# A change to a kernel

A Trainium2 kernel in raw Bass. Each change is traced through the code before it is run; then its result is given, and at the end why.

## The inputs

From the reference program:

~~~python
kernel_name = 'mk_audio_tower_d1_tok_audfeat512_r4_9cf363'
~~~

The reference program's inputs, by name, type and shape:

~~~text
x: float32 [64, 750, 2]
L0_tok_W: float32 [256, 128]
L0_tok_b: float32 [128]
L0_tok_gamma: float32 [128]
L0_tok_beta: float32 [128]
L0_attn_in_proj_w: float32 [384, 128]
L0_attn_in_proj_b: float32 [384]
L0_attn_out_proj_w: float32 [128, 128]
L0_attn_out_proj_b: float32 [128]
L0_attn_t: float32 [8]
L0_ffn_router_w: float32 [16, 128]
L0_ffn_gate_w: float32 [16, 128, 256]
L0_ffn_up_w: float32 [16, 128, 256]
L0_ffn_down_w: float32 [16, 256, 128]
~~~

## The kernel

This version passes the check below. Parts that the changes do not touch are left out, as marked.

~~~python
from contextlib import ExitStack
import numpy as np
import concourse.bass as bass
from concourse import mybir
F32 = mybir.dt.float32
U32 = mybir.dt.uint32
I32 = mybir.dt.int32
ALU = mybir.AluOpType
ACT = mybir.ActivationFunctionType
AX_X = mybir.AxisListType.X
P = 128
B = 64
S = 10
T = S // 2
D = 128
H = 8
DH = D // H
E = 16
F = 256
TOPK = 2
TOK = B * S
CHUNKS = S + 1
WROW = 2 * F + F
MAXB = TOK // P
NOV = (TOK * TOPK - E) // P
BLK = E + 1
ROWS = E * TOK
ROW = D + 2
NBUF = 4
FILL = 10
EPS_TOK = 1e-3
EPS_LN = 1e-5
FAR = -1e30
C_ID = 0
C_TRI = C_ID + P
C_ONE = C_TRI + P
C_HEAD = C_ONE + P
C_IOTA = C_HEAD + (2 * S - 1) * H
C_EBASE = C_IOTA + E
C_PAR = C_EBASE + E
C_DIST = C_PAR + P
C_HALF = C_DIST + T * S
C_THR = C_HALF + T
C_BLK = C_THR + MAXB - 1
C_DST = C_BLK + NOV
C_WQKV = C_DST + TOPK * T
C_WOUT = C_WQKV + 3 * D
C_WROUTE = C_WOUT + D
C_BQKV = C_WROUTE + E
C_END = C_BQKV + 3
# ... lines 51 to 68 left out
def audio_tower(nc, first, rows_d, gb, t_head, table, expert_w, out):
    with ExitStack() as ctx:
        def sb(name, shape, dt=F32):
            return ctx.enter_context(nc.sbuf_tensor(name, shape, dt))
        def sem(name):
            return ctx.enter_context(nc.semaphore(name))
        ps = ctx.enter_context(nc.psum_tensor("ps", [P, 8, 512], F32))
# ... lines 76 to 85 left out
        stats = sb("stats", [P, T, 6])
        mv = sb("mv", [P, T, 2])
        mve = sb("mve", [P, T])
        rstd = sb("rstd", [P, T])
        nmr = sb("nmr", [P, T])
# ... lines 91 to 99 left out
        bias = sb("bias", [2, T, S * H])
        prod = sb("prod", [P, T, S * P])
        sT = sb("sT", [S * H, T, P])
        mx = sb("mx", [P, 2, H])
        sc = sb("sc", [P, 2, S * H])
# ... lines 105 to 112 left out
        h2 = sb("h2", [P, T, D])
        pay = sb("pay", [P, TOPK, T, ROW])
# ... lines 115 to 124 left out
        slotf = sb("slotf", [P, T, TOPK])
        slot = sb("slot", [P, T, TOPK], U32)
        ovm = sb("ovm", [1, E, MAXB - 1])
        nov = sb("nov", [1, E])
# ... lines 129 to 137 left out
        blank = sb("blank", [P, FILL, ROW])
        xs = sb("xs", [P, NBUF, ROW])
        meta = sb("meta", [P, BLK + NOV, 2])
        xsT = sb("xsT", [P, NBUF, P])
        sg = sb("sg", [P, NBUF, F])
        hid = sb("hid", [P, 2, F])
        hidT = sb("hidT", [P, 2, 2, P])
        ys = sb("ys", [P, NBUF, D])
        yi = sb("yi", [P, NBUF], U32)
        yb = sb("yb", [P, T, TOPK, D])
        acc = sb("acc", [P, T, D])
        fin = sb("fin", [P, T, D])
        disp = nc.dram_tensor("disp", [ROWS, ROW], F32).ap()
        ybuf = nc.dram_tensor("ybuf", [TOPK * TOK, D], F32).ap()
        in_first = sem("in_first")
        in_rows = sem("in_rows")
        in_ln = sem("in_ln")
        in_head = sem("in_head")
        in_table = sem("in_table")
# ... lines 157 to 159 left out
        ones_set = sem("ones_set")
# ... lines 161 to 176 left out
        v_ready = sem("v_ready")
# ... lines 178 to 182 left out
        scores_ps = sem("scores_ps")
        sub_ready = sem("sub_ready")
        exp_ready = sem("exp_ready")
        pn_ready = sem("pn_ready")
        pv_ready = sem("pv_ready")
# ... lines 188 to 190 left out
        a_ps = sem("a_ps")
        pl = sem("pl")
        stats_ready = sem("stats_ready")
        nmr_ready = sem("nmr_ready")
        x2_ready = sem("x2_ready")
        h2_ready = sem("h2_ready")
# ... lines 197 to 222 left out
        over_done = sem("over_done")
        yb_in = [sem(f"yb_in{n}") for n in range(2)]
        fin_ready = sem("fin_ready")
        s_out = sem("s_out")
        ident = cst[:, C_ID:C_ID + P]
        outW = cst[:, C_WOUT:C_WOUT + D]
        routeW = cst[:, C_WROUTE:C_WROUTE + E]
        SCORES = (0, 4, 5, 6, 7)
        HEADS, ROUTE = 1, 2
        VALUES = 5
        IDLE = 7
        DISPATCHED = (0, 0, 1, 2, 5, 8, TOPK * T)
        EARLY = 2
        GATE, ROWS_T, HID_T, RESULT = (0, 1, 3, 4), 5, 6, (7, 2)
        FIRST_ROWS = (5, 6, 7)
        HALVES = ((0, 3), (3, T))
        def products(engine, i, a=0, b=S):
            return engine.tensor_tensor(
                prod[:, i, a * P:b * P].rearrange("p (k r b) -> p k r b", k=b - a, r=2),
                qT[:, i * P:(i + 1) * P].rearrange("p (r b) -> p r b", r=2).unsqueeze(1)
                .broadcast_to([P, b - a, 2, B]),
                kT[:, a * B:b * B].rearrange("p (k b) -> p k b", k=b - a).unsqueeze(2)
                .broadcast_to([P, b - a, 2, B]), ALU.mult)
        def weighted_values(engine, i):
            return engine.tensor_tensor(
                prodv[:, i % 2, :].rearrange("p (n d) -> p n d", d=DH),
                v[:, :].rearrange("p (n d) -> p n d", d=DH),
                pn[:, i % 2, :].unsqueeze(2).broadcast_to([P, S * H, DH]), ALU.mult)
        def twice(t):
            return (xnT[:, 2 * t:2 * t + 2, :, :],
                    ps[:, t, P:2 * P].rearrange("p (r b) -> p r b", r=2).unsqueeze(2).broadcast_to([P, 2, 2, B]))
        def stream_ps(t):
            return ps[:, SCORES[t], 3 * P:3 * P + D]
        block = ctx.enter_context(nc.Block())
        @block.sync
        def _(sp):
            sp.dma_start(xw[:, :], first).then_inc(in_first, 16)
            sp.dma_start(headT[:, :], t_head.partition_broadcast(2)).then_inc(in_head, 16)
            sp.wait_ge(s_blank, 2)
            sp.wait_ge(in_table, 16)
            sp.dma_start(disp.rearrange("(p n r) c -> p n (r c)", p=P, r=FILL),
                         blank[:, :, :].rearrange("p r c -> p (r c)").unsqueeze(1)
                         .broadcast_to([P, ROWS // P // FILL, FILL * ROW])).then_inc(s_filled, 16)
            for g in range(0, E, NBUF):
                sp.dma_start(expW[:, g * WROW:(g + NBUF) * WROW],
                             expert_w[:, g * WROW:(g + NBUF) * WROW]).then_inc(in_expert, 16)
            sp.wait_ge(s_disp, 16 * T * TOPK)
            for u in range(NBUF):
                sp.dma_start(xs[:, u, :], disp[u * TOK:u * TOK + P, :]).then_inc(xs_in[u], 16)
            with sp.Fori(1, E // NBUF) as g:
                for u in range(NBUF):
                    row = sp.snap((g * NBUF + u) * TOK)
                    sp.wait_ge(xs_used, g * NBUF + (u - NBUF + 1))
                    sp.dma_start(xs[:, u, :], disp[bass.ds(row, P), :]).then_inc(xs_in[u], 16)
            sp.wait_ge(ctl_ready, 1)
            n_over = sp.value_load(ctl[0:1, 0:1], min_val=0, max_val=NOV)
            row = sp.value_load(ctl[0:1, 1 + NOV:2 + NOV], min_val=0, max_val=ROWS // P - 1) * P
            sp.wait_ge(xs_used, E - NBUF + 1)
            sp.dma_start(xs[:, 0, :], disp[bass.ds(row, P), :]).then_inc(xs_in[0], 16)
            with sp.If(n_over > 1):
                with sp.Fori(1, NOV) as i:
                    with sp.If(i < n_over):
                        row = sp.snap(sp.value_load(ctl[0:1, bass.ds(i + (1 + NOV), 1)],
                                                    min_val=0, max_val=ROWS // P - 1) * P)
                        sp.wait_ge(y_ready, i + E)
                        sp.dma_start(xs[:, 0, :], disp[bass.ds(row, P), :]).then_inc(xs_over, 16)
                        sp.wait_ge(y_over, i * 16)
                        sp.sem_inc(over_done, 1)
            for u in range(NBUF):
                sp.wait_ge(y_out[u], 16 * (E // NBUF + (u == 0)))
            yv = ybuf.rearrange("(t j p) c -> p t j c", j=TOPK, p=P)
            for n, (a, b) in enumerate(HALVES):
                sp.dma_start(yb[:, a:b, :, :], yv[:, a:b, :, :]).then_inc(yb_in[n], 16)
            ov = out.rearrange("b (t r) d -> r b t d", r=2)
            for n, (a, b) in enumerate(HALVES):
                sp.wait_ge(fin_ready, n + 1)
                sp.dma_start(ov[0][:, a:b, :], fin[0:B, a:b, :]).then_inc(s_out, 16)
            sp.wait_ge(s_out, 16 * 4)
        @block.gpsimd
        def _(pool):
            nc.gpsimd.memset(blank[:, :, :], 0.0).then_inc(s_blank, 1)
            pool.wait_ge(s_blank, 1)
            nc.gpsimd.memset(blank[:, :, D:D + 1], float(4 * TOPK * TOK)).then_inc(s_blank, 1)
            pool.wait_ge(in_table, 16)
            def power(n, a, b):
                pool.wait_ge(var_ready, n)
                nc.gpsimd.tensor_tensor(rstd[:, a:b], mve[:, a:b], cst[:, C_HALF + a:C_HALF + b],
                                        ALU.pow).then_inc(rstd_ready, 1)
            for n in range(4):
                power(1 + n, *HALVES[n % 2])
            pool.wait_ge(in_ln, 16)
            pool.wait_ge(h_ready, 2)
            nc.gpsimd.tensor_tensor(hb[:, :, :], h[:, :, :], gbo[:, 2, :].unsqueeze(1).broadcast_to([P, T, D]),
                                    ALU.add).then_inc(hb_ready, 1)
            pool.wait_ge(k_ready, 1)
            pool.wait_ge(q_ready, 1)
            for i in range(EARLY, T):
                products(nc.gpsimd, i).then_inc(prod_ready, 1)
            def weigh(i):
                pool.wait_ge(v_ready, 1)
                pool.wait_ge(pn_ready, i + 1)
                weighted_values(nc.gpsimd, i).then_inc(pv_ready, 1)
            weigh(1)
            def dispatch(t, j):
                if t == 0 and j == 0:
                    pool.wait_ge(s_filled, 16)
                pool.wait_ge(slot_ready, t + 1)
                pool.wait_ge(x2_ready, TOPK * t + j + 1)
                nc.gpsimd.indirect_dma_start(
                    out=disp, out_offset=bass.IndirectOffsetOnAxis(ap=slot[:, t, j:j + 1], axis=0),
                    in_=pay[:, j, t, :], in_offset=None).then_inc(s_disp, 16)
            def scale_and_shift(t):
                pool.wait_ge(stats_ready, t + 1)
                nc.gpsimd.tensor_scalar(mve[:, t:t + 1], mv[:, t, 1:2], EPS_LN, None, ALU.add).then_inc(pl, 1)
                pool.wait_ge(pl, 3 * t + 1)
                nc.gpsimd.tensor_tensor(rstd[:, t:t + 1], mve[:, t:t + 1], cst[:, C_HALF + t:C_HALF + t + 1],
                                        ALU.pow).then_inc(pl, 1)
                pool.wait_ge(pl, 3 * t + 2)
                nc.gpsimd.tensor_scalar(nmr[:, t:t + 1], mv[:, t, 0:1], rstd[:, t:t + 1], -1.0,
                                        ALU.mult, ALU.mult).then_inc(pl, 1)
                pool.wait_ge(pl, 3 * t + 3)
                pool.sem_inc(nmr_ready, 1)
            for j in range(1, T + 2):
                if j <= T:
                    scale_and_shift(j - 1)
                if j + 1 < T:
                    weigh(j + 1)
                for n in range(DISPATCHED[j - 1], DISPATCHED[j]):
                    dispatch(n // TOPK, n % TOPK)
            def scatter(u, done):
                nc.gpsimd.indirect_dma_start(
                    out=ybuf, out_offset=bass.IndirectOffsetOnAxis(ap=yi[:, u:u + 1], axis=0),
                    in_=ys[:, u, :], in_offset=None, bounds_check=TOPK * TOK - 1,
                    oob_is_err=False).then_inc(done, 16)
            with pool.Fori(0, E // NBUF) as g:
                for u in range(NBUF):
                    pool.wait_ge(y_ready, g * NBUF + (u + 1))
                    pool.sem_inc(y_taken, 1)
                    scatter(u, y_out[u])
# ... lines 362 to 371 left out
        def _(act):
            act.wait_ge(tokB_clear, 1)
            act.dma_start(tokB[0:1, :], rows_d).then_inc(in_rows, 16)
            act.dma_start(gbo[:, :, :].rearrange("p a d -> p (a d)"), gb.partition_broadcast(P)).then_inc(in_ln, 16)
            act.dma_start(cst[:, :], table).then_inc(in_table, 16)
            act.wait_ge(ones_set, 1)
            nc.scalar.activation(actw[:, :], ones[0:1, 0:1], ACT.Exp)
            act.wait_ge(in_table, 16)
            for t in range(0, T, 2):
                act.wait_ge(xnT_ps, t + 1)
                nc.scalar.copy(*twice(t)).then_inc(xnT_even, 1)
            act.wait_ge(qk_ps, 1)
            nc.scalar.activation(kT[:, :], ps[:, 0:2, :].rearrange("p a b -> p (a b)")[:, 0:TOK],
                                 ACT.Identity, bias=cst[:, C_BQKV + 1:C_BQKV + 2]).then_inc(k_ready, 1)
            act.wait_ge(v_ps, 1)
            nc.scalar.copy(v[:, :], ps[:, VALUES:VALUES + 3, :].rearrange("p a b -> p (a b)")[:, 0:S * D]
                           ).then_inc(v_ready, 1)
            def exponent(i):
                act.wait_ge(sub_ready, i + 1)
                nc.scalar.activation(ex[:, i % 2, :], sc[:, i % 2, :], ACT.Exp).then_inc(exp_ready, 1)
            def take_scores(i):
                act.wait_ge(sT_ps, i + 1)
                nc.scalar.copy(sT[:, i, :], ps[0:S * H, SCORES[i], P:2 * P]).then_inc(sT_ready, 1)
            take_scores(0)
            exponent(0)
            take_scores(1)
            for j in range(T + 1):
                t = j - 1
                if j + 1 < T:
                    exponent(j + 1)
                if j + 2 < T:
                    take_scores(j + 2)
                if j >= 1:
                    act.wait_ge(nmr_ready, t + 1)
                    for n in range(TOPK):
                        nc.scalar.activation(pay[:, n, t, 0:D], stream_ps(t), ACT.Identity,
                                             bias=nmr[:, t:t + 1], scale=rstd[:, t:t + 1]).then_inc(x2_ready, 1)
                    nc.scalar.copy(h2[:, t, :], stream_ps(t)).then_inc(h2_ready, 1)
                    act.wait_ge(x2T_ps, t + 1)
                    nc.scalar.copy(x2T[:, t, :], ps[:, ROUTE, 0:P]).then_inc(x2T_ready, 1)
                if j < T:
                    act.wait_ge(o_ps, j + 1)
                    nc.scalar.activation(oT[:, j, :], ps[:, HEADS, 0:P], ACT.Identity,
                                         bias=cst[:, C_BQKV + 2:C_BQKV + 3]).then_inc(oT_ready, 1)
                if j >= 1:
                    act.wait_ge(top_ready, t + 1)
                    nc.scalar.activation(ed[:, t:t + 1], top[:, t, 0:1], ACT.Exp, bias=top[:, t, 1:2],
                                         scale=-1.0).then_inc(ed_ready, 1)
            nc.scalar.activation(actw[:, :], ones[0:1, 0:1], ACT.Silu)
            def take_rows(b, src, e, bank=ROWS_T):
                act.wait_ge(xsT_ps, e + 1)
                nc.scalar.copy(xsT[:, b, :], ps[:, bank, 0:P]).then_inc(xsT_ready, 1)
                nc.scalar.copy(meta[:, bass.ds(e, 1), :].rearrange("p a c -> p (a c)"),
                               xs[:, src, D:ROW]).then_inc(xs_used, 1)
            def silu(b, e):
                act.wait_ge(g_ps, e + 1)
                nc.scalar.activation(sg[:, b, :], ps[:, GATE[b], 0:F], ACT.Silu).then_inc(sg_ready, 1)
            AHEAD = 3
            for e in range(AHEAD):
                take_rows(e, e, e, FIRST_ROWS[e])
            with act.Fori(0, E // NBUF - 1) as g:
                for u in range(NBUF):
                    silu(u, g * NBUF + u)
                    take_rows((u + AHEAD) % NBUF, (u + AHEAD) % NBUF, g * NBUF + (u + AHEAD))
            for e in range(E - NBUF, BLK):
                silu(e % NBUF, e)
                if e + AHEAD < BLK:
                    take_rows((e + AHEAD) % NBUF, (e + AHEAD) % NBUF, e + AHEAD)
            n_over = act.value_load(ctl[0:1, 0:1], min_val=0, max_val=NOV)
            with act.If(n_over > 1):
                with act.Fori(1, NOV) as i:
                    with act.If(i < n_over):
                        take_rows(0, 0, i + E)
                        silu(0, i + E)
            ov = out.rearrange("b (t r) d -> r b t d", r=2)
            for n, (a, b) in enumerate(HALVES):
                act.wait_ge(fin_ready, n + 1)
                act.dma_start(ov[1][:, a:b, :], fin[B:P, a:b, :]).then_inc(s_out, 16)
        @block.vector
        def _(dve):
            count = [0]
            def mark(ins):
                count[0] += 1
                ins.then_inc(dv, 1)
                return count[0]
            def need(step):
                dve.wait_ge(dv, step)
# ... lines 459 to 464 left out
            def centre(n, a, b):
                for t in range(a, b):
                    dve.wait_ge(proj_ps, t + 1)
                    got = mark(nc.vector.bn_stats(stats[:, t, :], ps[:, t, 0:D]))
                    if t > a:
                        need(aggregated)
# ... lines 471 to 474 left out
                need(aggregated)
                nc.vector.tensor_scalar(mve[:, a:b], mv[:, a:b, 1], EPS_TOK, None, ALU.add).then_inc(var_ready, 1)
                return mark(nc.vector.scalar_tensor_tensor(pg[:, b - 1, :], ps[:, b - 1, 0:D], mv[:, b - 1, 0:1],
                                                           gbo[:, 0, :], ALU.subtract, ALU.mult))
            def scale(n, a, b, centred):
                dve.wait_ge(rstd_ready, n)
                need(centred)
# ... lines 482 to 491 left out
                need(got)
                nc.vector.tensor_scalar(mve[:, a:b], mv[:, a:b, 1], EPS_LN, None, ALU.add).then_inc(var_ready, 1)
            def normal(n, a, b):
                dve.wait_ge(rstd_ready, n)
                for t in range(a, b):
                    nc.vector.tensor_scalar(xn[:, t, :], h[:, t, :], mv[:, t, 0:1], rstd[:, t:t + 1],
                                            ALU.subtract, ALU.mult).then_inc(xn_ready, 1)
            (a0, b0), (a1, b1) = HALVES
            c0 = centre(1, a0, b0)
# ... lines 501 to 510 left out
            need(mark(nc.vector.scalar_tensor_tensor(sig[:, 1, :], sig[:, 0, :], 2.0, sig[:, 0, :],
                                                     ALU.mult, ALU.mult)))
            need(mark(nc.vector.tensor_scalar(sig[:, 2, :], sig[:, 1, :], 1e-37, None, ALU.max)))
            need(mark(nc.vector.reciprocal(sig[:, 3, :], sig[:, 2, :])))
            dve.wait_ge(in_table, 16)
            need(mark(nc.vector.tensor_tensor(
                bias[:, :, :].rearrange("r t (k h) -> r (t k) h", h=H),
                cst[0:2, C_DIST:C_DIST + T * S].unsqueeze(2).broadcast_to([2, T * S, H]),
                sig[:, 3, :].unsqueeze(1).broadcast_to([2, T * S, H]), ALU.mult)))
            nc.vector.tensor_scalar(bias[:, :, :], bias[:, :, :], FAR, None, ALU.max).then_inc(bias_ready, 1)
            nc.vector.tensor_copy(pay[:, :, :, D], cst[:, C_DST:C_WQKV].rearrange("p (j t) -> p j t", j=TOPK))
            dve.wait_ge(qk_ps, 2)
            nc.vector.tensor_scalar(qT[:, :], ps[:, 2:4, :].rearrange("p a b -> p (a b)")[:, 0:TOK],
                                    cst[:, C_BQKV:C_BQKV + 1], None, ALU.add).then_inc(q_ready, 1)
            dve.wait_ge(k_ready, 1)
            dve.wait_ge(q_ready, 1)
            for i in range(EARLY):
                for a in range(0, S, S // 2):
                    products(nc.vector, i, a, a + S // 2).then_inc(prod_first, 1)
            def minus_max_and_stats(i, t):
                score, add = i < T, 0 <= t < T
                if score:
                    b = i % 2
                    dve.wait_ge(scores_ps, i + 1)
                    s = ps[:, SCORES[i], 0:S * H].rearrange("p (k h) -> p k h", h=H)
                    most = mark(nc.vector.tensor_reduce(mx[:, b, :], s.rearrange("p k h -> p h k"), AX_X, ALU.max))
                    need(most)
                    nc.vector.tensor_tensor(
                        sc[:, b, :].rearrange("p (k h) -> p k h", h=H), s,
                        mx[:, b, :].unsqueeze(1).broadcast_to([P, S, H]), ALU.subtract).then_inc(sub_ready, 1)
                if add:
                    dve.wait_ge(a_ps, t + 1)
                    need(mark(nc.vector.bn_stats(stats[:, t, :], stream_ps(t))))
                    nc.vector.bn_aggr(mv[:, t, :], stats[:, t, :]).then_inc(stats_ready, 1)
            def softmax_and_slots(i, t):
                soft, place = i < T, t >= 0
                if place:
                    dve.wait_ge(ed_ready, t + 1)
                    one = mark(nc.vector.tensor_scalar(ed1[:, t:t + 1], ed[:, t:t + 1], 1.0, None, ALU.add))
                if soft:
                    b = i % 2
                    dve.wait_ge(exp_ready, i + 1)
                    total = mark(nc.vector.tensor_reduce(den[:, b, :], ex[:, b, :].rearrange("p (k h) -> p h k", h=H),
                                                         AX_X, ALU.add))
                if place:
                    need(one)
                    best = mark(nc.vector.reciprocal(pay[:, 0, t, D + 1:ROW], ed1[:, t:t + 1]))
                    dve.wait_ge(rank_ps, t + 1)
                    picked = mark(nc.vector.tensor_tensor(
                        spick[:, t, :, :], oh[:, t, :, :],
                        ps[:, SCORES[t], 2 * P:2 * P + E].unsqueeze(1).broadcast_to([P, TOPK, E]), ALU.mult))
                if soft:
                    need(total)
                    inverse = mark(nc.vector.reciprocal(rden[:, b, :], den[:, b, :]))
                if place:
                    need(best)
                    mark(nc.vector.tensor_tensor(pay[:, 1, t, D + 1:ROW], ed[:, t:t + 1], pay[:, 0, t, D + 1:ROW],
                                                 ALU.mult))
                    need(picked)
                    row = mark(nc.vector.tensor_reduce(slotf[:, t, :], spick[:, t, :, :], AX_X, ALU.add))
                if soft:
                    need(inverse)
                    nc.vector.tensor_tensor(
                        pn[:, b, :].rearrange("p (k h) -> p k h", h=H),
                        ex[:, b, :].rearrange("p (k h) -> p k h", h=H),
                        rden[:, b, :].unsqueeze(1).broadcast_to([P, S, H]), ALU.mult).then_inc(pn_ready, 1)
                if place:
                    mark(nc.vector.tensor_tensor(cum[:, t + 1, :], cum[:, t, :], mask[:, t, :], ALU.add))
                    need(row)
                    nc.vector.tensor_copy(slot[:, t, :], slotf[:, t, :]).then_inc(slot_ready, 1)
            def sum_keys(i):
                nc.vector.tensor_reduce(osum[:, i % 2, :], prodv[:, i % 2, :].rearrange("p (k c) -> p c k", k=S),
                                        AX_X, ALU.add).then_inc(osum_ready, 1)
            def route(i):
                dve.wait_ge(lg_ps, i + 1)
                lg = ps[:, ROUTE, P:P + E]
                nc.vector.max(top[:, i, :], lg).then_inc(top_ready, 1)
                dve.wait_ge(top_ready, i + 1)
                need(mark(nc.vector.max_index(topi[:, i, :], top[:, i, :], lg)))
                need(mark(nc.vector.tensor_copy(idxf[:, i, :], topi[:, i, 0:TOPK])))
                need(mark(nc.vector.tensor_tensor(
                    oh[:, i, :, :], cst[:, C_IOTA:C_IOTA + E].unsqueeze(1).broadcast_to([P, TOPK, E]),
                    idxf[:, i, :].unsqueeze(2).broadcast_to([P, TOPK, E]), ALU.is_equal)))
                nc.vector.tensor_tensor(mask[:, i, :], oh[:, i, 0, :], oh[:, i, 1, :], ALU.add).then_inc(mask_ready, 1)
            minus_max_and_stats(0, -1)
            softmax_and_slots(0, -1)
            for j in range(T + 2):
                minus_max_and_stats(j + 1, j - 1)
                if j == 0:
                    dve.wait_ge(v_ready, 1)
                    dve.wait_ge(pn_ready, 1)
                    weighted = mark(weighted_values(nc.vector, 0))
                softmax_and_slots(j + 1, j - 2)
                if j < T:
                    if j == 0:
                        need(weighted)
                    else:
                        dve.wait_ge(pv_ready, j)
                    sum_keys(j)
                if 1 <= j <= T:
                    route(j - 1)
            dve.wait_ge(cnt_ps, 1)
            cnt = ps[0:1, ROUTE, P + 2 * E:P + 3 * E]
            need(mark(nc.vector.tensor_tensor(ovm[:, :, :], cnt.unsqueeze(2).broadcast_to([1, E, MAXB - 1]),
                                              cst[0:1, C_THR:C_BLK].unsqueeze(1).broadcast_to([1, E, MAXB - 1]),
                                              ALU.is_gt)))
            need(mark(nc.vector.tensor_reduce(nov[:, :], ovm[:, :, :], AX_X, ALU.add)))
            need(mark(nc.vector.tensor_tensor_scan(novi[:, :], cst[0:1, C_ONE:C_ONE + E], nov[:, :], 0.0,
                                                   ALU.mult, ALU.add)))
            mark(nc.vector.tensor_copy(ctl[0:1, 0:1], novi[0:1, E - 1:E]))
            need(mark(nc.vector.tensor_tensor(
                eom[:, :, :], novi[0:1, :].unsqueeze(1).broadcast_to([1, NOV, E]),
                cst[0:1, C_BLK:C_BLK + NOV].unsqueeze(2).broadcast_to([1, NOV, E]), ALU.is_le)))
            mark(nc.vector.tensor_tensor(eov[:, :, :], eom[:, :, :], nov[0:1, :].unsqueeze(1)
                                         .broadcast_to([1, NOV, E]), ALU.mult))
            need(mark(nc.vector.tensor_reduce(eof[:, :], eom[:, :, :], AX_X, ALU.add)))
            mark(nc.vector.tensor_reduce(eob[:, :], eov[:, :, :], AX_X, ALU.add))
            need(mark(nc.vector.tensor_scalar(eof2[:, :], eof[:, :], float(E - 1), None, ALU.min)))
            mark(nc.vector.tensor_copy(ctl[0:1, 1:1 + NOV], eof2[:, :]))
            need(mark(nc.vector.scalar_tensor_tensor(eor[:, :], eof2[:, :], float(MAXB), cst[0:1, C_BLK:C_BLK + NOV],
                                                     ALU.mult, ALU.add)))
            need(mark(nc.vector.tensor_tensor(eor2[:, :], eor[:, :], eob[:, :], ALU.subtract)))
            need(mark(nc.vector.tensor_scalar(eor[:, :], eor2[:, :], 1.0, float(ROWS // P - 1), ALU.add, ALU.min)))
            need(mark(nc.vector.tensor_copy(ctl[0:1, 1 + NOV:], eor[:, :])))
            nc.vector.sem_inc(ctl_ready, 1)
            def gated(b, e):
                dve.wait_ge(sg_ready, e + 1)
                nc.vector.tensor_tensor(hid[:, b % 2, :], sg[:, b, :], ps[:, GATE[b], F:2 * F],
                                        ALU.mult).then_inc(hid_ready, 1)
            def take_hidden(b, e):
                dve.wait_ge(hidT_ps, e + 1)
                nc.vector.tensor_copy(hidT[:, b, :, :].rearrange("p c s -> p (c s)"),
                                      ps[:, HID_T, 0:F]).then_inc(hidT_ready, 1)
            def result(b, u, e):
                dve.wait_ge(y_ps, e + 1)
                nc.vector.tensor_copy(yi[:, u:u + 1], meta[:, bass.ds(e, 1), 0:1].rearrange("p a c -> p (a c)"))
                nc.vector.tensor_scalar(ys[:, u, :], ps[:, RESULT[b], 0:D],
                                        meta[:, bass.ds(e, 1), 1:2].rearrange("p a c -> p (a c)"), None,
                                        ALU.mult).then_inc(y_ready, 1)
# ... lines 650 to 655 left out
            def later(k, e):
                if not (isinstance(e, int) and e + 1 >= BLK):
                    gated((k + 2) % NBUF, e + 1)
                take_hidden((k + 1) % 2, e)
                dve.wait_ge(y_out[k], (e - (k + 1)) * (16 // NBUF))
                result(k % 2, k, e - 1)
# ... lines 662 to 668 left out
            n_over = dve.value_load(ctl[0:1, 0:1], min_val=0, max_val=NOV)
            dve.wait_ge(y_out[1], 16 * (E // NBUF))
            with dve.If(n_over > 1):
                with dve.Fori(1, NOV) as i:
                    with dve.If(i < n_over):
                        gated(0, i + E)
                        take_hidden(0, i + E)
                        result(0, 1, i + E)
            dve.wait_ge(h2_ready, T)
            for n, (a, b) in enumerate(HALVES):
                dve.wait_ge(yb_in[n], 16)
                need(mark(nc.vector.tensor_tensor(acc[:, a:b, :], h2[:, a:b, :], yb[:, a:b, 0, :], ALU.add)))
                nc.vector.tensor_tensor(fin[:, a:b, :], acc[:, a:b, :], yb[:, a:b, 1, :], ALU.add).then_inc(fin_ready, 1)
        @block.tensor
        def _(pe):
            mm = nc.tensor.matmul
            def keep_clock(n):
                for _ in range(n):
                    mm(ps[:, IDLE, 0:P], zeros[:, :], zeros[:, :], start=True, stop=True)
            pe.wait_ge(zeros_set, 1)
            keep_clock(8)
            pe.wait_ge(in_rows, 16)
# ... lines 691 to 703 left out
            def values(k):
                return mm(ps[:, VALUES + k // 4, (k % 4) * D:(k % 4 + 1) * D],
                          xnT[:, k, :, :].rearrange("p r b -> p (r b)"),
                          cst[:, C_WQKV + 2 * D:C_WQKV + 3 * D], start=True, stop=True)
# ... lines 708 to 715 left out
            last.then_inc(v_ps, 1)
            def scores(i, first=0, end=S):
                o = ps[0:S * H, SCORES[i], P:2 * P]
                if first == 0:
                    if i == 0:
                        pe.wait_ge(bias_ready, 1)
                        pe.wait_ge(k_ready, 1)
                    if i == 2:
                        pe.wait_ge(v_ready, 1)
                    mm(o, bias[:, i, :], cst[0:2, C_PAR:C_PAR + P], start=True, stop=False)
                    if i >= EARLY:
                        pe.wait_ge(prod_ready, i + 1 - EARLY)
                for k in range(first, end):
                    if i < EARLY and k % (S // 2) == 0:
                        pe.wait_ge(prod_first, 2 * i + k // (S // 2) + 1)
                    w = C_HEAD + (S - 1 - k) * H
                    last = mm(o, cst[:, w:w + S * H], prod[:, i, k * P:(k + 1) * P], start=False, stop=(k == S - 1))
                if end == S:
                    last.then_inc(sT_ps, 1)
            def scores_T(i):
                pe.wait_ge(sT_ready, i + 1)
                nc.tensor.transpose(ps[:, SCORES[i], 0:S * H], sT[:, i, :],
                                    cst[0:S * H, C_ID:C_ID + S * H]).then_inc(scores_ps, 1)
            def heads_T(i):
                pe.wait_ge(osum_ready, i + 1)
                nc.tensor.transpose(ps[:, HEADS, 0:P], osum[:, i % 2, :], ident).then_inc(o_ps, 1)
            def stream(i):
                if i == 0:
                    pe.wait_ge(hb_ready, 1)
                pe.wait_ge(sub_ready, i + 1)
                mm(stream_ps(i), ident, hb[:, i, :], start=True, stop=False)
            def project(i):
                pe.wait_ge(oT_ready, i + 1)
                mm(stream_ps(i), oT[:, i, :], outW, start=False, stop=True).then_inc(a_ps, 1)
            def normal_T(i):
                pe.wait_ge(x2_ready, TOPK * i + 1)
                nc.tensor.transpose(ps[:, ROUTE, 0:P], pay[:, 0, i, 0:D], ident).then_inc(x2T_ps, 1)
            def logits(i):
                pe.wait_ge(x2T_ready, i + 1)
                mm(ps[:, ROUTE, P:P + E], x2T[:, i, :], routeW, start=True, stop=True).then_inc(lg_ps, 1)
            def first_rows(i):
                pe.wait_ge(h2_ready, i + 1)
                o = ps[:, SCORES[i], 2 * P:2 * P + E]
                mm(o, ones[0:1, :], cst[0:1, C_EBASE:C_EBASE + E], start=True, stop=False)
                if i >= 1:
                    pe.wait_ge(slot_ready, i)
                    mm(o, cst[:, C_ONE:C_ONE + P], cum[:, i, :], start=False, stop=False)
            def ranks(i):
                o = ps[:, SCORES[i], 2 * P:2 * P + E]
                pe.wait_ge(mask_ready, i + 1)
                mm(o, cst[:, C_TRI:C_TRI + P], mask[:, i, :], start=False, stop=True).then_inc(rank_ps, 1)
            scores(0)
            scores(1, 0, 4)
            scores_T(0)
            scores(1, 4, S)
            scores(2, 0, 4)
            scores_T(1)
            scores(2, 4, S)
            scores(3)
            for j in range(T + 1):
                if j < T:
                    stream(j)
                if j >= 1:
                    normal_T(j - 1)
                if j < T:
                    heads_T(j)
                if j + 2 < T:
                    scores_T(j + 2)
                if j >= 1:
                    logits(j - 1)
                if j < T:
                    project(j)
                if j >= 1:
                    first_rows(j - 1)
                    ranks(j - 1)
                if j == 0:
                    scores(4)
            pe.wait_ge(slot_ready, T)
            mm(ps[:, ROUTE, P + 2 * E:P + 3 * E], cst[:, C_ONE:C_ONE + P], cum[:, T, :],
               start=True, stop=True).then_inc(cnt_ps, 1)
            keep_clock(16)
            pe.wait_ge(in_expert, 16 * (E // NBUF))
            def rows_T(src, e, landed, count, bank=ROWS_T):
                pe.wait_ge(landed, count)
                nc.tensor.transpose(ps[:, bank, 0:P], xs[:, src, 0:D], ident).then_inc(xsT_ps, 1)
            def gate_up(b, e, w):
                pe.wait_ge(xsT_ready, e + 1)
                mm(ps[:, GATE[b], :], xsT[:, b, :], expW[:, bass.ds(w * WROW, 2 * F)],
                   start=True, stop=True).then_inc(g_ps, 1)
            def hidden_T(b, e):
                pe.wait_ge(hid_ready, e + 2)
                for c in range(2):
                    last = nc.tensor.transpose(ps[:, HID_T, c * P:(c + 1) * P],
                                               hid[:, b, c * P:(c + 1) * P], ident)
                last.then_inc(hidT_ps, 1)
            def down(b, e, w):
                pe.wait_ge(hidT_ready, e + 1)
                for c in range(2):
                    last = mm(ps[:, RESULT[b], 0:D], hidT[:, b, c, :],
                              expW[:, bass.ds(w * WROW + (2 * F + c * D), D)], start=(c == 0), stop=(c == 1))
                last.then_inc(y_ps, 1)
# ... lines 817 to 855 left out
_ARGS = ["first", "rows", "gb", "t_head", "table", "expert_w"]
def kernel(x, L0_tok_W, L0_tok_b, L0_tok_gamma, L0_tok_beta, L0_attn_in_proj_w, L0_attn_in_proj_b,
# ... lines 858 to 882 left out
    for name in _ARGS:
        v = a(data[name])
        arrays[name + "_dram"] = v
        args.append(nc.dram_tensor(name + "_dram", v.shape, _mybir.dt.from_np(v.dtype), kind="ExternalInput").ap())
    out = nc.dram_tensor("out_dram", (B, S, D), _mybir.dt.float32, kind="ExternalOutput").ap()
# ... lines 888 to 891 left out
~~~

## The check

Each version is built for the chip and then run in the instruction-level simulator with its race detector on. The run must end, and the outputs must be finite and agree with the reference within bounds. A version can fail by a data race, a semaphore race, a deadlock, NaN or inf, wrong values, a read of memory that it has not written, or a refusal by the build. The simulator fills memory that was never written with NaN and refuses most reads of bytes that still belong to an earlier tile. The race detector takes semaphore waits and drains, with what follows from them, as order. Queue order serves between TensorE's matmuls and transposes, except in the row-tile case below; on another engine it does not order a compute instruction's write after an earlier compute instruction's read, whatever the distance. It also counts as data races, when nothing orders them, two engines on one PSUM bank and 32-partition quadrant, reads included; two matmuls from different row tiles of one tiling mode into one bank and quadrant; and two Pool instructions in which different Q7 cores both read or both write the same 16 partitions, the cores being counted from each operand's start partition. A wait on an engine's compute instruction covers its earlier compute instructions. Most reads of SBUF or PSUM bytes last written under another tensor's name are refused, padding included.

## Change 1, to the kernel above

~~~diff
--- before.py
+++ after.py
@@ -144,7 +144,7 @@
         hidT = sb("hidT", [P, 2, 2, P])
         ys = sb("ys", [P, NBUF, D])
         yi = sb("yi", [P, NBUF], U32)
-        yb = sb("yb", [P, T, TOPK, D])
+        yb = sb("yb", [P, TOPK, T, D])
         acc = sb("acc", [P, T, D])
         fin = sb("fin", [P, T, D])
         disp = nc.dram_tensor("disp", [ROWS, ROW], F32).ap()
@@ -231,7 +231,7 @@
         HEADS, ROUTE = 1, 2
         VALUES = 5
         IDLE = 7
-        DISPATCHED = (0, 0, 1, 2, 5, 8, TOPK * T)
+        SENT = (0, 0, 1, 4, 8, TOPK * T)
         EARLY = 2
         GATE, ROWS_T, HID_T, RESULT = (0, 1, 3, 4), 5, 6, (7, 2)
         FIRST_ROWS = (5, 6, 7)
@@ -290,14 +290,12 @@
                         sp.sem_inc(over_done, 1)
             for u in range(NBUF):
                 sp.wait_ge(y_out[u], 16 * (E // NBUF + (u == 0)))
-            yv = ybuf.rearrange("(t j p) c -> p t j c", j=TOPK, p=P)
-            for n, (a, b) in enumerate(HALVES):
-                sp.dma_start(yb[:, a:b, :, :], yv[:, a:b, :, :]).then_inc(yb_in[n], 16)
-            ov = out.rearrange("b (t r) d -> r b t d", r=2)
-            for n, (a, b) in enumerate(HALVES):
-                sp.wait_ge(fin_ready, n + 1)
-                sp.dma_start(ov[0][:, a:b, :], fin[0:B, a:b, :]).then_inc(s_out, 16)
-            sp.wait_ge(s_out, 16 * 4)
+            yv = ybuf.rearrange("(t j p) c -> j p t c", j=TOPK, p=P)
+            for n in range(TOPK):
+                sp.dma_start(yb[:, n, :, :], yv[n]).then_inc(yb_in[n], 16)
+            sp.wait_ge(fin_ready, 1)
+            sp.dma_start(out.rearrange("b (t r) d -> r b t d", r=2)[0], fin[0:B, :, :]).then_inc(s_out, 16)
+            sp.wait_ge(s_out, 16 * 2)
         @block.gpsimd
         def _(pool):
             nc.gpsimd.memset(blank[:, :, :], 0.0).then_inc(s_blank, 1)
@@ -322,7 +320,6 @@
                 pool.wait_ge(v_ready, 1)
                 pool.wait_ge(pn_ready, i + 1)
                 weighted_values(nc.gpsimd, i).then_inc(pv_ready, 1)
-            weigh(1)
             def dispatch(t, j):
                 if t == 0 and j == 0:
                     pool.wait_ge(s_filled, 16)
@@ -342,13 +339,15 @@
                                         ALU.mult, ALU.mult).then_inc(pl, 1)
                 pool.wait_ge(pl, 3 * t + 3)
                 pool.sem_inc(nmr_ready, 1)
-            for j in range(1, T + 2):
-                if j <= T:
-                    scale_and_shift(j - 1)
-                if j + 1 < T:
-                    weigh(j + 1)
-                for n in range(DISPATCHED[j - 1], DISPATCHED[j]):
+            sent = 0
+            for j in range(T + 1):
+                if j < T:
+                    scale_and_shift(j)
+                if EARLY <= j + 2 < T:
+                    weigh(j + 2)
+                for n in range(sent, SENT[j]):
                     dispatch(n // TOPK, n % TOPK)
+                sent = SENT[j]
             def scatter(u, done):
                 nc.gpsimd.indirect_dma_start(
                     out=ybuf, out_offset=bass.IndirectOffsetOnAxis(ap=yi[:, u:u + 1], axis=0),
@@ -392,27 +391,32 @@
             def take_scores(i):
                 act.wait_ge(sT_ps, i + 1)
                 nc.scalar.copy(sT[:, i, :], ps[0:S * H, SCORES[i], P:2 * P]).then_inc(sT_ready, 1)
-            take_scores(0)
-            exponent(0)
-            take_scores(1)
+            def normalised(t, n):
+                act.wait_ge(nmr_ready, t + 1)
+                nc.scalar.activation(pay[:, n, t, 0:D], stream_ps(t), ACT.Identity,
+                                     bias=nmr[:, t:t + 1], scale=rstd[:, t:t + 1]).then_inc(x2_ready, 1)
+            for i in range(2):
+                take_scores(i)
+                exponent(i)
+            take_scores(2)
             for j in range(T + 1):
                 t = j - 1
-                if j + 1 < T:
-                    exponent(j + 1)
-                if j + 2 < T:
-                    take_scores(j + 2)
                 if j >= 1:
-                    act.wait_ge(nmr_ready, t + 1)
-                    for n in range(TOPK):
-                        nc.scalar.activation(pay[:, n, t, 0:D], stream_ps(t), ACT.Identity,
-                                             bias=nmr[:, t:t + 1], scale=rstd[:, t:t + 1]).then_inc(x2_ready, 1)
+                    normalised(t, 0)
                     nc.scalar.copy(h2[:, t, :], stream_ps(t)).then_inc(h2_ready, 1)
                     act.wait_ge(x2T_ps, t + 1)
                     nc.scalar.copy(x2T[:, t, :], ps[:, ROUTE, 0:P]).then_inc(x2T_ready, 1)
+                    normalised(t, 1)
+                if 1 <= j and j + 2 < T:
+                    exponent(j + 2)
                 if j < T:
                     act.wait_ge(o_ps, j + 1)
                     nc.scalar.activation(oT[:, j, :], ps[:, HEADS, 0:P], ACT.Identity,
                                          bias=cst[:, C_BQKV + 2:C_BQKV + 3]).then_inc(oT_ready, 1)
+                if j == 0:
+                    exponent(2)
+                if j + 3 < T:
+                    take_scores(j + 3)
                 if j >= 1:
                     act.wait_ge(top_ready, t + 1)
                     nc.scalar.activation(ed[:, t:t + 1], top[:, t, 0:1], ACT.Exp, bias=top[:, t, 1:2],
@@ -443,10 +447,8 @@
                     with act.If(i < n_over):
                         take_rows(0, 0, i + E)
                         silu(0, i + E)
-            ov = out.rearrange("b (t r) d -> r b t d", r=2)
-            for n, (a, b) in enumerate(HALVES):
-                act.wait_ge(fin_ready, n + 1)
-                act.dma_start(ov[1][:, a:b, :], fin[B:P, a:b, :]).then_inc(s_out, 16)
+            act.wait_ge(fin_ready, 1)
+            act.dma_start(out.rearrange("b (t r) d -> r b t d", r=2)[1], fin[B:P, :, :]).then_inc(s_out, 16)
         @block.vector
         def _(dve):
             count = [0]
@@ -527,21 +529,18 @@
             for i in range(EARLY):
                 for a in range(0, S, S // 2):
                     products(nc.vector, i, a, a + S // 2).then_inc(prod_first, 1)
-            def minus_max_and_stats(i, t):
-                score, add = i < T, 0 <= t < T
-                if score:
-                    b = i % 2
-                    dve.wait_ge(scores_ps, i + 1)
-                    s = ps[:, SCORES[i], 0:S * H].rearrange("p (k h) -> p k h", h=H)
-                    most = mark(nc.vector.tensor_reduce(mx[:, b, :], s.rearrange("p k h -> p h k"), AX_X, ALU.max))
-                    need(most)
-                    nc.vector.tensor_tensor(
-                        sc[:, b, :].rearrange("p (k h) -> p k h", h=H), s,
-                        mx[:, b, :].unsqueeze(1).broadcast_to([P, S, H]), ALU.subtract).then_inc(sub_ready, 1)
-                if add:
-                    dve.wait_ge(a_ps, t + 1)
-                    need(mark(nc.vector.bn_stats(stats[:, t, :], stream_ps(t))))
-                    nc.vector.bn_aggr(mv[:, t, :], stats[:, t, :]).then_inc(stats_ready, 1)
+            def minus_max(i):
+                b = i % 2
+                dve.wait_ge(scores_ps, i + 1)
+                s = ps[:, SCORES[i], 0:S * H].rearrange("p (k h) -> p k h", h=H)
+                need(mark(nc.vector.tensor_reduce(mx[:, b, :], s.rearrange("p k h -> p h k"), AX_X, ALU.max)))
+                nc.vector.tensor_tensor(
+                    sc[:, b, :].rearrange("p (k h) -> p k h", h=H), s,
+                    mx[:, b, :].unsqueeze(1).broadcast_to([P, S, H]), ALU.subtract).then_inc(sub_ready, 1)
+            def stream_stats(t):
+                dve.wait_ge(a_ps, t + 1)
+                need(mark(nc.vector.bn_stats(stats[:, t, :], stream_ps(t))))
+                nc.vector.bn_aggr(mv[:, t, :], stats[:, t, :]).then_inc(stats_ready, 1)
             def softmax_and_slots(i, t):
                 soft, place = i < T, t >= 0
                 if place:
@@ -578,6 +577,10 @@
                     mark(nc.vector.tensor_tensor(cum[:, t + 1, :], cum[:, t, :], mask[:, t, :], ALU.add))
                     need(row)
                     nc.vector.tensor_copy(slot[:, t, :], slotf[:, t, :]).then_inc(slot_ready, 1)
+            def weigh(i):
+                dve.wait_ge(v_ready, 1)
+                dve.wait_ge(pn_ready, i + 1)
+                return mark(weighted_values(nc.vector, i))
             def sum_keys(i):
                 nc.vector.tensor_reduce(osum[:, i % 2, :], prodv[:, i % 2, :].rearrange("p (k c) -> p c k", k=S),
                                         AX_X, ALU.add).then_inc(osum_ready, 1)
@@ -592,23 +595,31 @@
                     oh[:, i, :, :], cst[:, C_IOTA:C_IOTA + E].unsqueeze(1).broadcast_to([P, TOPK, E]),
                     idxf[:, i, :].unsqueeze(2).broadcast_to([P, TOPK, E]), ALU.is_equal)))
                 nc.vector.tensor_tensor(mask[:, i, :], oh[:, i, 0, :], oh[:, i, 1, :], ALU.add).then_inc(mask_ready, 1)
-            minus_max_and_stats(0, -1)
+            minus_max(0)
             softmax_and_slots(0, -1)
+            weighted = weigh(0)
+            minus_max(1)
             for j in range(T + 2):
-                minus_max_and_stats(j + 1, j - 1)
-                if j == 0:
-                    dve.wait_ge(v_ready, 1)
-                    dve.wait_ge(pn_ready, 1)
-                    weighted = mark(weighted_values(nc.vector, 0))
-                softmax_and_slots(j + 1, j - 2)
                 if j < T:
-                    if j == 0:
+                    if j < EARLY:
                         need(weighted)
                     else:
-                        dve.wait_ge(pv_ready, j)
+                        dve.wait_ge(pv_ready, j + 1 - EARLY)
                     sum_keys(j)
+                if j == 0:
+                    softmax_and_slots(1, -1)
+                    minus_max(2)
+                else:
+                    softmax_and_slots(j + 2, j - 2)
+                if j < T:
+                    stream_stats(j)
+                if j == 0:
+                    softmax_and_slots(2, -1)
+                    weighted = weigh(1)
                 if 1 <= j <= T:
                     route(j - 1)
+                if j + 3 < T:
+                    minus_max(j + 3)
             dve.wait_ge(cnt_ps, 1)
             cnt = ps[0:1, ROUTE, P + 2 * E:P + 3 * E]
             need(mark(nc.vector.tensor_tensor(ovm[:, :, :], cnt.unsqueeze(2).broadcast_to([1, E, MAXB - 1]),
@@ -675,10 +686,10 @@
                         take_hidden(0, i + E)
                         result(0, 1, i + E)
             dve.wait_ge(h2_ready, T)
-            for n, (a, b) in enumerate(HALVES):
-                dve.wait_ge(yb_in[n], 16)
-                need(mark(nc.vector.tensor_tensor(acc[:, a:b, :], h2[:, a:b, :], yb[:, a:b, 0, :], ALU.add)))
-                nc.vector.tensor_tensor(fin[:, a:b, :], acc[:, a:b, :], yb[:, a:b, 1, :], ALU.add).then_inc(fin_ready, 1)
+            dve.wait_ge(yb_in[0], 16)
+            need(mark(nc.vector.tensor_tensor(acc[:, :, :], h2[:, :, :], yb[:, 0, :, :], ALU.add)))
+            dve.wait_ge(yb_in[1], 16)
+            nc.vector.tensor_tensor(fin[:, :, :], acc[:, :, :], yb[:, 1, :, :], ALU.add).then_inc(fin_ready, 1)
         @block.tensor
         def _(pe):
             mm = nc.tensor.matmul
@@ -771,25 +782,35 @@
             scores(2, 0, 4)
             scores_T(1)
             scores(2, 4, S)
-            scores(3)
+            scores(3, 0, 4)
+            scores_T(2)
             for j in range(T + 1):
                 if j < T:
                     stream(j)
                 if j >= 1:
                     normal_T(j - 1)
-                if j < T:
-                    heads_T(j)
-                if j + 2 < T:
-                    scores_T(j + 2)
+                if j == 1:
+                    scores(4, 5, 7)
                 if j >= 1:
                     logits(j - 1)
                 if j < T:
+                    heads_T(j)
+                if j == 0:
+                    scores(3, 4, 6)
+                if j == 1:
+                    scores(4, 7, 8)
+                if j < T:
                     project(j)
+                if j == 0:
+                    scores(3, 6, S)
+                    scores(4, 0, 5)
+                    scores_T(3)
+                if j == 1:
+                    scores(4, 8, S)
+                    scores_T(4)
                 if j >= 1:
                     first_rows(j - 1)
                     ranks(j - 1)
-                if j == 0:
-                    scores(4)
             pe.wait_ge(slot_ready, T)
             mm(ps[:, ROUTE, P + 2 * E:P + 3 * E], cst[:, C_ONE:C_ONE + P], cum[:, T, :],
                start=True, stop=True).then_inc(cnt_ps, 1)
~~~

### Trace

1. The diff in order.
- `yb` becomes `[P, TOPK, T, D]`, same bytes. `DISPATCHED` becomes `SENT = (0, 0, 1, 4, 8, 10)`.
- SP: two `yb` loads, one per choice n; one output store from SP; final `s_out` wait is 32.
- Pool: the early `weigh(1)` is removed; the loop is now j = 0..5 with `scale_and_shift(j)`, `weigh(j + 2)` and dispatches up to `SENT[j]`.
- ACT: `normalised(t, n)` is split out; n = 1 now follows the `h2` and `x2T` copies. `exponent` and `take_scores` move. One output store.
- DVE: `minus_max` and `stream_stats` are split; `weigh(0)` and `weigh(1)` run here; the loop is reordered; the final sum is per choice.
- PE: `scores(3)` and `scores(4)` are cut in pieces in banks 6 and 7; `scores_T` and `heads_T` move.

2. Output tail. `yv[n]` is p, t, c over rows (2t+n)·128+p, matching `yb[:, n]`. Loads raise `yb_in[0]` and `yb_in[1]` to 16 each, and DVE waits on each before its read. `acc` is followed by `need(mark(...))`. `fin_ready` reaches 1, and SP and ACT both wait for 1. Two stores give `s_out` 32. This closes.

3. Does Pool still dispatch everything? Trips send 0, 0, 1, 3, 4, 2: ten in total, and `SENT[5]` exists. At j=4 it sends n=4..7, needing `slot_ready` 4 and `x2_ready` 8; `scale_and_shift(4)` has already been issued, so no cycle arises through `nmr_ready`. Each `dispatch` still waits `x2_ready` at 2t+j+1, and ACT still produces n=0 before n=1 of each t.

4. Deadlock in the prologue? ACT: take 0, exp 0, take 1, exp 1, take 2. `exponent(1)` needs `sub_ready` 2, from `minus_max(1)`, which needs `scores_ps` 2, from `scores_T(1)`, which needs `sT_ready` 2, already given. `scores_T(2)` needs take 2, which needs `scores(2, 4, S)`, issued earlier. No cycle.

5. Trip j=0. DVE sums keys 0, does softmax 1, then `minus_max(2)` on `scores_ps` 3. PE does `stream(0)`, `heads_T(0)`, `scores(3, 4, 6)`, `project(0)`; ACT supplies `oT` 0 before `exponent(2)`. `take_scores(3)` waits `sT_ps` 4 from `scores(3, 6, S)`, and `scores_T(3)` follows. DVE then has `a_ps` 1, `exp_ready` 3 and `scores_ps` 4. Trip j=1 repeats this with index 4: `take_scores(4)` follows `oT` 1, and `scores(4, 8, S)` follows `project(1)`.

6. Trip j=2 and on. DVE waits `pv_ready` 1, from Pool's `weigh(2)`, which needs `pn_ready` 3, produced in DVE's trip 0. `softmax_and_slots(4, 0)` needs `exp_ready` 5 (ACT at j=2, `sub_ready` 5 already given), `ed_ready` 1 and `rank_ps` 1 from trip 1. The last trips have DVE j=5 needing `ed_ready` 4 and `rank_ps` 4, and j=6 needing `rank_ps` 5. Everything moves forward.

7. Double buffers. Is `prodv` half 0 overwritten by Pool's `weigh(2)` before DVE's `sum_keys(0)` ends? `pn_ready` 3 comes from a DVE instruction after `sum_keys(0)`, and a wait covers earlier ones. `weigh(3)` likewise sits behind `sum_keys(1)`. `pn` half 0 is rewritten by softmax 2 after `need(weighted)`, and by softmax 4 after `pv_ready` 1. `ex` half 0 is rewritten by `exponent(2)` behind `sub_ready` 3, after softmax 0. `sc` and `mx` halves are rewritten after `exp_ready` of the older index. `osum` half 0 at trip 2 is behind `a_ps` 1, which follows `heads_T(0)` on PE.

8. Split accumulations. `scores(3)` in bank 6 and `scores(4)` in bank 7 each start once. Between their pieces PE writes banks 0, 1, 2 and 4 (plus the other score bank), so no start clears their bits. `stream(i)` starts in bank `SCORES[i]` only after `sub_ready` i+1, and no start enters that bank before `project(i)`.

9. The moved read of `stream_ps(t)`. Readers on ACT are `normalised(t, 0)`, the `h2` copy, and now, after `x2T_ready`, `normalised(t, 1)`. The next PE writer of that bank is `first_rows(t)`:
`pe.wait_ge(h2_ready, i + 1)` then `mm(o, ones[0:1, :], ..., start=True, stop=False)` into `SCORES[i]`, columns 256..271.
Before the change both activations preceded the `h2` copy, so `h2_ready` covered them. Now it covers only n=0. Does another wait cover n=1?

10. Trips j=1..4, t=j-1. PE runs `project(j)` before `first_rows(j - 1)`, and it waits `oT_ready` j+1. On ACT the `oT` activation of trip j comes after `normalised(t, 1)`. So for t=0..3 the read is covered: at j=1, `oT_ready` 2 follows the n=1 activation of t=0.

11. Trip j=5, t=4. `if j < T` is false, so there is no `stream`, `heads_T` or `project`. PE waits: `x2_ready` 9 in `normal_T(4)`, met by `normalised(4, 0)`; `x2T_ready` 5 in `logits(4)`, met by the `x2T` copy; `h2_ready` 5 in `first_rows(4)`. All three come from ACT instructions issued before `normalised(4, 1)`. The later `slot_ready` 4 wait stands after the first matmul and derives from `ed_ready` 4 and `rank_ps` 4, ACT and PE work of trip 4. Nothing orders `normalised(4, 1)` before that matmul.

12. Overlap. `SCORES[4]` is bank 7. `normalised(4, 1)` reads its columns 384..511 on partitions 0..127; the matmul writes columns 256..271 on 128 partitions of the same bank. The Trainium skill's PSUM page says collisions go by bank and 32-partition quadrant, even with disjoint columns. In the other direction, ACT's last waits before that read are `nmr_ready` 5 and `x2T_ps` 5, both earlier than `first_rows(4)`.

13. Weighing. No deadlock, wrong index or unwritten read was found in the printed lines; the omitted parts of centre, scale and constants are not judged. The fault of steps 11 and 12 has no ordering on any schedule: ACT reads bank 7 while PE may write it. The forecast is a data race over a PSUM bank.

Verdict before the run: it fails with a data race (chance of passing: 4 in 100).

### Result

The version failed with a data race.

~~~text
PsumBankConflict: PSUM bank conflict (core 0): PE WRITE(ps) and the earlier Activation READ(ps) both use PSUM bank 7, partitions 0-31, and nothing orders them: the earlier instruction is Activation instruction #48 and engine PE is only synchronized with Activation instructions through #47.
Prior Instruction I-483 : ACT Activation wait:S[nmr_ready]>=5 out=[dt.float32@pay_set+1170:[[1300, 128], [1, 128]]] in=[dt.float32@ps_set+3968:[[4096, 128], [1, 128]], dt.float32@nmr_set+4:[[5, 128], [1, 1]], dt.float32@rstd_set+4:[[5, 128], [1, 1]], 0] func=ActivationFunctionType.Identity  update:S[x2_ready]++1
Current Instruction I-1403 :  PE Matmult wait:S[h2_ready]>=5 out=[dt.float32@ps_set+3840:[[4096, 128], [1, 16]]] in=[dt.float32@cst_set+552:[[1305, 1], [1, 16]], dt.float32@ones_set:[[128, 1], [1, 128]]] start_tensor_calc=True stop_tensor_calc=False tile_size=(32, 128) tile_position=(0, 0) 
~~~

## Trying a fix

Steps 11 and 12 found it: I-483, waiting `nmr_ready` 5, is `normalised(4, 1)`; I-1403, waiting `h2_ready` 5, opens `first_rows(4)` in bank 7. ACT is covered only through #47, the `x2T` copy. The matmul must await the second activation's `x2_ready` increment.

~~~diff
--- before.py
+++ after.py
@@ -766,5 +766,5 @@
                 mm(ps[:, ROUTE, P:P + E], x2T[:, i, :], routeW, start=True, stop=True).then_inc(lg_ps, 1)
             def first_rows(i):
-                pe.wait_ge(h2_ready, i + 1)
+                pe.wait_ge(x2_ready, TOPK * (i + 1))
                 o = ps[:, SCORES[i], 2 * P:2 * P + E]
                 mm(o, ones[0:1, :], cst[0:1, C_EBASE:C_EBASE + E], start=True, stop=False)
~~~

Count 2(i + 1) is reached by `normalised(i, 1)`; the wait also covers the earlier `h2` copy, so every ACT read of that bank precedes the overwrite. No cycle: that activation needs `nmr_ready` and `x2T_ps`, both supplied before `first_rows(i)`. DVE still waits `h2_ready` for the sum. Other rewritten buffers and banks recount as ordered; the remaining risk is a second race in the reordered loops or a left-out line. Chance of passing: 88 in 100.

The patched version passed the check.

The run confirms that the one changed wait orders the reported pair and that no second fault shows in the check; the patched version was not run on a chip. It cures the fault. In the last trip the first matmul of `first_rows(4)` can no longer overlap `normalised(4, 1)`, as it must not. By the printed code, moving the `h2` copy after `normalised(t, 1)` would also serve; that was not run.

## Why change 1 failed

The deciding rule stands in the check and in the Trainium skill's PSUM page: two engines on one bank and quadrant, with nothing ordering them, conflict even at disjoint columns. The page measures PSUM_COLLISION and wrong read data on trn2, so a chip would be harmed whenever the two overlap (not run).

In the earlier kernel both `pay` activations came before `nc.scalar.copy(h2[:, t, :], stream_ps(t))`, so the copy's semaphore covered them.

The trace in hindsight. Step 11 decided it, naming the read, the write and the missing `project` of trip j=5; step 12 gave the bank and both column ranges, which the message's offsets confirm.

Step 8 is false in "PE writes banks 0, 1, 2 and 4 (plus the other score bank)": `scores_T(2)`, issued after `scores(3, 0, 4)`, also writes `SCORES[2]`, bank 5. Its finding holds that no start clears the bits of either sum: nothing else writes bank 6 between the pieces of `scores(3)`, nor bank 7 between those of `scores(4)`.

The patched version, which differs only in the wait, settles for the simulator the doubts on deadlock, double buffers and the output tail in steps 2 to 8. The parts that step 13 set aside, centre, scale and constants, did not matter.

To carry over. When a PSUM access is moved behind the instruction whose semaphore used to cover it, check every later access by another engine, reads included, to that bank and 32-partition quadrant, above all in the last loop trip, where a guarded-out instruction may have carried the only other wait.
